# A change to a kernel

A Trainium2 kernel in raw Bass. Each change is traced through the code before it is run; then its result is given, and at the end why.

## The inputs

The reference program's inputs, by name, type and shape:

~~~text
x: float32 [3125, 256]
src: int32 [100000]
dst: int32 [100000]
edge_weight: float32 [100000]
L0_gnn_W: float32 [2, 256, 256]
L0_gnn_attn_l: float32 [2, 256]
L0_gnn_attn_r: float32 [2, 256]
L0_gnn_bias: float32 [2, 256]
L0_ffn_Wg: float32 [256, 8]
L0_ffn_bg: float32 [8]
L0_ffn_W1: float32 [8, 256, 512]
L0_ffn_b1: float32 [8, 512]
L0_ffn_W2: float32 [8, 512, 256]
L0_ffn_b2: float32 [8, 256]
L1_ffn_W_gat: float32 [256, 16]
L1_ffn_att_src: float32 [4, 4]
L1_ffn_att_dst: float32 [4, 4]
L1_ffn_b_gat: float32 [16]
L1_ffn_ln_gamma: float32 [16]
L1_ffn_ln_beta: float32 [16]
L1_ffn_W1: float32 [4, 256, 512]
L1_ffn_b1: float32 [4, 512]
L1_ffn_W2: float32 [4, 512, 256]
L1_ffn_b2: float32 [4, 256]
L1_ffn_edge_index: int32 [2, 65536]
L2_gnn_W_nb: float32 [256, 256]
L2_gnn_b_nb: float32 [256]
L2_gnn_W_self: float32 [256, 256]
L2_gnn_b_self: float32 [256]
L2_ffn_router_w1: float32 [256, 128]
L2_ffn_router_b1: float32 [128]
L2_ffn_router_w2: float32 [128, 6]
L2_ffn_router_b2: float32 [6]
L2_ffn_expert_w1: float32 [6, 256, 256]
L2_ffn_expert_b1: float32 [6, 256]
L2_ffn_expert_w2: float32 [6, 256, 256]
L2_ffn_expert_b2: float32 [6, 256]
L2_ffn_expert_w3: float32 [6, 256, 256]
L2_ffn_expert_b3: float32 [6, 256]
L3_gnn_W: float32 [256, 8, 32]
L3_gnn_att_src: float32 [8, 32]
L3_gnn_att_dst: float32 [8, 32]
L3_gnn_bias: float32 [256]
L3_ffn_router_w: float32 [8, 256]
L3_ffn_w1: float32 [8, 256, 256]
L3_ffn_b1: float32 [8, 256]
L3_ffn_w2: float32 [8, 256, 256]
L3_ffn_b2: float32 [8, 256]
~~~

## The kernel

This version passes the check below. Parts that the changes do not touch are left out, as marked.

~~~python
from contextlib import ExitStack, contextmanager
import concourse.bass as bass
from concourse import mybir
ALU = mybir.AluOpType
ACT = mybir.ActivationFunctionType
F32 = mybir.dt.float32
I32 = mybir.dt.int32
BF16 = mybir.dt.bfloat16
U32 = mybir.dt.uint32
AX = mybir.AxisListType.X
P = 128
D = 256
KT = D // P
LN_EPS = 1e-5
SLOPE = 0.2
U = 5
SLOTS = 8
DIGITS = 4
RING = 8
WIDE = 8 * SLOTS
HALO = 64
ENTRY = WIDE + SLOTS
# ... lines 23 to 31 left out
class Stage:
    def __init__(self, nc, name):
        self.nc, self.name = nc, name
        self.stack = ExitStack()
        self.sems = []
    def sb(self, name, shape, dt=F32):
        return self.stack.enter_context(self.nc.sbuf_tensor(f"{self.name}_{name}", shape, dt))
    def sem(self, name):
        s = self.nc.alloc_semaphore(f"{self.name}_{name}")
        self.sems.append(s)
        return s
@contextmanager
def stage(nc, name):
    st = Stage(nc, name)
    yield st
# ... lines 47 to 52 stand in the diff
    def __call__(self, ins):
        self.n += 1
        ins.then_inc(self.sem, 1)
        self.eng.wait_ge(self.sem, self.n)
    def add(self, ins):
        self.n += 1
        ins.then_inc(self.sem, 1)
    def join(self):
        self.eng.wait_ge(self.sem, self.n)
# ... lines 62 to 64 left out
def when(eng, c, sem, value):
    eng.wait_ge(sem, value)
    eng.sem_inc(c.passed, 1)
class Graph:
    def __init__(self, nc, c, tag, dst, src, edges, F, hist, table, base_row, entries):
        self.tag, self.dst, self.src, self.edges, self.F, self.hist = tag, dst, src, edges, F, hist
        self.table, self.base_row, self.entries = table, base_row, entries
        self.whole = edges // F
        self.rest = edges - self.whole * F
        self.even = self.whole - self.whole % 16
        self.parts = [(lo, hi) for lo, hi in ((0, self.even), (self.even, self.whole)) if hi > lo]
        self.loads = len(self.parts) + (1 if self.rest else 0)
        self.rounds = F // (2 * hist)
        assert self.rounds * 2 * hist == F
        self.last_entry = entries.shape[0] - 1
        self.blocks = table.shape[0] // (P * SLOTS)
        self.trash = self.blocks - c.NT - SLOTS
        self.chunks = -(-edges // WIDE)
        self.keys = nc.dram_tensor(f"{tag}_keys", (1, P * c.NT), F32, kind="Internal").ap()
        self.ranked = nc.dram_tensor(f"{tag}_ranked", (P * c.NT, 4), I32, kind="Internal").ap()
    def allot(self, st, NT):
        sb = lambda n, shape, dt=F32: st.sb(f"{self.tag}_{n}", shape, dt)
        sem = lambda n: st.sem(f"{self.tag}_{n}")
# ... lines 88 to 101 left out
        self.shift, self.shift_i, self.held = sb("shift", [P, NT]), sb("shift_i", [P, NT], I32), sb("held", [P, NT])
        self.moved = sb("moved", [P, SLOTS, NT])
        self.values = sb("values", [P, P, self.hist], BF16)
        self.chain, self.loaded, self.cleared = sem("chain"), sem("loaded"), sem("cleared")
# ... lines 106 to 111 left out
def build_graphs(nc, c, m, g, weight, weights_main, wide_row, setting, x):
    NT = c.NT
    HALF = 7
    FLIP = (2, 7)
    F, FG = m.F, g.F
# ... lines 117 to 119 left out
    first, second = (nc.dram_tensor(f"main_{n}", (P * F + HALO, 2), I32, kind="Internal").ap() for n in ("first", "second"))
    ranks = nc.dram_tensor("gate_ranks", (P * NT, 1), I32, kind="Internal").ap()
    with stage(nc, "graphs") as st:
        sb, sem = st.sb, st.sem
# ... lines 124 to 173 left out
        with nc.Block() as block:
            @block.scalar
            def _(act):
                def signs_of(s, lo):
# ... lines 178 to 182 left out
                    for t in range(lo, NT):
                        if t > lo:
                            act.wait_ge(s.signed, t - lo)
                        act.activation(signs[:, :], s.key_all[:, 0:NT * P], ACT.Sign, bias=s.against[:, t:t + 1],
                                       accum_out=s.rank[:, t:t + 1]).then_inc(s.signed, 1)
                    act.wait_ge(s.signed, NT - lo)
# ... lines 189 to 204 left out
            def _(sp):
                def rows_of(s, tile, ap):
                    for lo, hi in s.parts:
                        sp.dma_start(tile[lo:hi, :], ap[lo * s.F:hi * s.F].rearrange("(p f) -> p f", f=s.F)).then_inc(s.loaded, 16)
                    if s.rest:
                        sp.dma_start(tile[s.whole:s.whole + 1, 0:s.rest],
                                     ap[s.whole * s.F:s.edges].rearrange("(a f) -> a f", a=1)).then_inc(s.loaded, 16)
# ... lines 212 to 215 left out
                sp.dma_start(before_i[1:1 + behind, :], m.dst[0:behind * F].rearrange("(p f) -> p f", f=F)[:, F - 1:F],
                             allow_slow_non_contiguous=True).then_inc(m.loaded, 16)
# ... lines 218 to 280 left out
            def _(dve):
# ... lines 282 to 295 left out
                def sort_rows():
# ... lines 297 to 308 left out
                    held, spare_keys = sorted_in
                    size = 2
                    while size < FG:
                        j = size // 2
                        while j:
# ... lines 314 to 320 left out
                            held, spare_keys = spare_keys, held
# ... lines 322 to 324 left out
                def sort_across(held, spare_keys):
                    ch = g.ch
                    pairs = lambda j, y: (lambda tile: tile.rearrange("p (i two r) -> p i two r", two=2, r=j)[:, :, y, :])
                    for k in range(8):
                        ch(dve.tensor_scalar(held, held, sign[:, k:k + 1], None, ALU.mult))
                        for back in range(2):
# ... lines 331 to 336 left out
                            while j:
# ... lines 338 to 343 left out
                                held, spare_keys = spare_keys, held
# ... lines 345 to 518 left out
                def fill(s, ways):
                    ch, row, held, scan, left, dest, spare, chunk_f = s.ch, s.row, s.held, s.scan, s.left, s.dest, s.spare, s.chunk_f
# ... lines 521 to 567 left out
                dve.wait_ge(m.loaded, 16 * (3 * m.loads + 1))
# ... lines 569 to 574 left out
                dve.wait_ge(g.loaded, 16 * 2 * g.loads)
# ... lines 576 to 647 left out
            def _(pool):
# ... lines 649 to 698 left out
                pool.wait_ge(ranks_in, 16)
                for t in range(NT):
                    pool.indirect_dma_start(
                        out=c.place[:, t:t + 1], out_offset=None, in_=ranks[:, :],
                        in_offset=bass.IndirectOffsetOnAxis(ap=c.node[:, t:t + 1].bitcast(U32), axis=0),
                        bounds_check=last_node, oob_is_err=False).then_inc(placed, 16)
# ... lines 705 to 711 stand in the diff
    V = H if lead else 0
    row_width = 2 * D if xn_rows else width + H + (1 if lead else 0) + (H if place is not None else 0)
    row_out = D if xn_rows else width + H + (H if place is not None else 0)
    by_vector = row_bias is not None
    copied_rows = rows is not None and not by_vector
    vector_reads = bool(attend) or neighbours is not None or scores is not None or add or by_vector
    with stage(nc, name) as st:
        sb, sem = st.sb, st.sem
        w = ready if ready is not None else sb("w", [P, KT, N])
# ... lines 721 to 723 left out
        out_rows = sb("rows", [P, c.NT, row_width]) if rows is not None and kept_rows is None else None
# ... lines 725 to 729 left out
        bias_all = sb("bias", [P, N]) if bias is not None else None
        row_bias_all = sb("row_bias", [P, V + width]) if by_vector else None
        if hidden:
            w1 = sb("w1", [P, KT, P])
            b1 = sb("b1", [P, 1])
            hid = sb("hid", [P, U, P])
        chain_sem, loaded, weighed, flipped_w = (sem(n) for n in ("chain", "loaded", "weighed", "flipped_w"))
# ... lines 737 to 770 left out
        if by_vector:
            loads.append((row_bias_all[:, V:V + width], row_bias.rearrange("(o n) -> o n", o=1).broadcast_to([P, width])))
        if hidden:
            loads.append((w1[:, :, :], hidden[0].rearrange("(k p) n -> p k n", p=P)))
            loads.append((b1[:, :], hidden[1].rearrange("(p o) -> p o", o=1)))
        with nc.Block() as block:
            @block.sync
            def _(sp):
# ... lines 779 to 784 stand in the diff
                        sp.wait_ge(evacuated, (i + 1) * U)
                        sp.dma_start(own[i * (U * P):(i + 1) * (U * P), 0:row_width].rearrange("(j p) w -> p j w", p=P),
                                     out_rows[:, i * U:(i + 1) * U, :]).then_inc(stored, 16)
                    sp.wait_ge(stored, 16 * NB)
                if xn_to is not None:
                    for i in range(NB):
                        sp.wait_ge(normed, i + 1)
                        sp.dma_start(xn_to[i * (U * P):(i + 1) * (U * P), :].rearrange("(j p) d -> p j d", p=P),
# ... lines 793 to 795 left out
            def _(dve):
                ch = Chain(dve, chain_sem)
# ... lines 798 to 818 left out
                def weigh():
                    if loads:
                        dve.wait_ge(loaded, 16 * len(loads))
# ... lines 822 to 872 left out
            def _(pe):
# ... lines 874 to 909 left out
                if transposed:
                    pe.wait_ge(loaded, 16 * len(loads))
# ... lines 912 to 923 left out
            def _(act):
# ... lines 925 to 939 left out
                def products_out(i):
                    if hidden:
                        for j in range(U):
                            act.wait_ge(hidden_in, i * U + j + 1)
                            act.activation(hid[:, j, :], ps[:, 3 + j, 0:P], ACT.Relu, bias=b1[:, :]).then_inc(hidden_out, 1)
# ... lines 945 to 959 left out
            def _(pool):
# ... lines 961 to 976 left out
                pool.wait_ge(spread, (16 if place is None else 32) * c.NT)
def count_neighbours(nc, c, name, table, base_row, counts):
    PAIRS, HI, SUBS = (c.NT + 1) // 2, c.NT, 8
    J = P // SUBS
    HALF, PIECES = SUBS // 2, 5
# ... lines 982 to 986 left out
    with stage(nc, name) as st:
        sb, sem = st.sb, st.sem
# ... lines 989 to 993 left out
        lo, hi, values = sb("lo", [P, 2, P, J], BF16), sb("hi", [P, 2, HI, J], BF16), sb("values", [P, P, J], BF16)
        held = sb("held", [P, 2, HI, 2 * P])
# ... lines 996 to 1000 left out
        chain_sem, sized, spread, known = (sem(n) for n in ("chain", "sized", "spread", "known"))
# ... lines 1002 to 1011 left out
        def fetch(eng, tile, landed, i, k, units):
            for par in range(2):
                b = eng.value_load(base_row[0:1, bass.ds(i * 2 + par, 1)], min_val=0, max_val=blocks - 2 * UNITS)
                at = (b + k * UNITS) % units
                eng.dma_start(tile[:, par, :].rearrange("p (u s) -> p u s", s=SLOTS),
                              table[bass.ds(at * (P * SLOTS), P * WIDE), 0].rearrange("(u p s) -> p u s", p=P, s=SLOTS)).then_inc(landed, 16)
# ... lines 1018 to 1028 left out
        with nc.Block() as block:
            @block.sync
            def _(sp):
# ... lines 1032 to 1043 left out
                with sp.Fori(0, trips_n) as e:
                    when(sp, c, added_x, e + 1)
                    i = sp.value_load(where_i[0:1, 0:1], min_val=0, max_val=PAIRS - 1)
                    with sp.Fori(0, trips_h) as h:
                        rows, block = piece(i, h)
                        sp.dma_start(rows, block).then_inc(stored_x, 16)
# ... lines 1050 to 1053 left out
            def _(pool):
# ... lines 1055 to 1060 left out
                with pool.Fori(0, trips_n) as e:
# ... lines 1062 to 1066 left out
                    with pool.Fori(0, trips_h) as h:
                        rows, block = piece(i, h)
                        pool.dma_start(block, rows).then_inc(held_x_in, 16)
# ... lines 1070 to 1236 left out
def attend_dense(nc, c, name, counts, rows, own_rows, out, clear):
    RW = D + 2
    HI, G, Q = c.NT, 2, 5
    QH, W = HI // Q, G * P
    NG = (c.NT + G - 1) // G
    LAST, COLS = c.NT - (NG - 1) * G, NG * G
# ... lines 1243 to 1247 left out
        sb, sem = st.sb, st.sem
        all_rows = sb("all_rows", [P, HI, RW])
        held = sb("held", [P, 2, HI, W])
# ... lines 1251 to 1255 left out
        upper, lower, top = (sb(n, [P, 1]) for n in ("upper", "lower", "top"))
        er, z, m, self_w, self_low = (sb(n, [P, COLS]) for n in ("er", "z", "m", "self_w", "self_low"))
        factors = sb("factors", [P, 6, COLS])
        den, ref = sb("den", [P, COLS]), sb("ref", [P, COLS])
        has, now, rden = (sb(n, [P, G]) for n in ("has", "now", "rden"))
        fade, mix = sb("fade", [P, 2, G]), sb("mix", [P, 2, G])
        warmed, warm = sb("warmed", [P, 1]), sem("warm")
        chain_sem, cleared, loaded, known = (sem(n) for n in ("chain", "cleared", "loaded", "known"))
# ... lines 1264 to 1271 left out
        own = own_rows[:, :].rearrange("p (t w) -> p t w", w=RW)
# ... lines 1273 to 1487 left out
                def join(b, g, q):
                    n = b * NG + g
                    when(dve, c, lifted, n * Q + (q + 1))
                    if q not in BY_VECTOR:
                        dve.tensor_tensor(chunk(q), chunk(q), low_of(n * Q + q), ALU.max).then_inc(joined, 1)
                        return
                    when(dve, c, multiplied, n * Q + (q + 1))
                    for h in range(QH):
                        at = q * QH + h
                        ins = dve.scalar_tensor_tensor(w[:, at, :], spread_too(n), factors[:, A, at:at + 1], low_at(n * Q + q, h), ALU.mult, ALU.max)
                    ins.then_inc(joined, 1)
# ... lines 1499 to 1567 left out
def attend_features(nc, c, name, counts, base_row, rows, own, neighbours, out):
    HI, G, Q = c.NT, 2, 5
    QH, W = HI // Q, G * P
    NG = (c.NT + G - 1) // G
    whole, ST = c.N // P, 3 * D
    SPAN, EXACT, PARTS = 60.0, 256, 3
    assert HI == Q * QH and KT == 2
    state = nc.dram_tensor(f"{name}_state", (NG * G * P, ST), F32, kind="Internal").ap()
    with stage(nc, name) as st:
        sb, sem = st.sb, st.sem
        table = sb("table", [P, PARTS, HI, 2 * D], BF16)
        whole_rows = sb("whole_rows", [P, QH, 2 * D])
        held, count = sb("held", [P, 2, QH * W]), sb("count", [P, HI, W], BF16)
# ... lines 1581 to 1589 left out
        top, scale, whole_sum, has = sb("top", [P, G, D]), sb("scale", [P, G, D]), sb("sums", [P, G, 2 * D]), sb("has", [P, G, D])
# ... lines 1591 to 1594 left out
        chain_sem, cleared, begun, known = (sem(n) for n in ("chain", "cleared", "begun", "known"))
# ... lines 1596 to 1598 left out
        apart, raised, ready, multiplied = (sem(n) for n in ("apart", "raised", "ready", "multiplied"))
# ... lines 1600 to 1868 left out
def attend_heads_beside_experts(nc, c, name, table, base_row, rows, H, bias, tiny, router, w_in, b_in, w_out, b_out, out):
    DH = D // H
    VW = H * (DH + 1)
    RW = D + H
    HALF = SLOTS // 2
    E, HT = w_in.shape[0], w_in.shape[2] // P
    G = 4
# ... lines 1876 to 1879 left out
    with stage(nc, name) as st:
        sb, sem = st.sb, st.sem
# ... lines 1882 to 1885 left out
        top, rden = sb("top", [P, H]), sb("rden", [P, H])
        acc, flat = sb("acc", [P, H, DH + 1]), sb("flat", [P, D])
        bias_all = sb("bias", [P, D])
        w1, w2, wr = sb("w1", [P, E, KT, HT * P]), sb("w2", [P, E, HT, D]), sb("wr", [P, KT, E])
        b1, b2 = sb("b1", [P, E, HT]), sb("b2", [E, D])
# ... lines 1891 to 1897 left out
        chain_sem, loaded, weights_in, arrived = (sem(n) for n in ("chain", "loaded", "weights_in", "arrived"))
# ... lines 1899 to 1904 left out
        product, hidden, used, added, stored = (sem(n) for n in ("product", "hidden", "used", "added", "stored"))
# ... lines 1906 to 1909 left out
        def tiles(eng, tile, step):
            def attend(t, *halves):
                b0 = eng.value_load(base_row[0:1, bass.ds(t, 1)], min_val=0, max_val=blocks - 2)
                b1 = eng.value_load(base_row[0:1, bass.ds(t + 1, 1)], min_val=2, max_val=blocks - 1)
# ... lines 1914 to 1934 left out
        with nc.Block() as block:
            @block.sync
            def _(sp):
                total = sp.value_load(base_row[0:1, c.NT:c.NT + 1], min_val=1, max_val=blocks - 2 * RING)
                def load(b, a):
                    sp.dma_start(idx[:, a, :], table[bass.ds(b * (P * SLOTS), P * SLOTS), 0].rearrange(
                        "(p s) -> p s", s=SLOTS)).then_inc(idx_in[a], 16)
                for a in range(RING):
                    load(a, a)
                sp.dma_start(bias_all[:, :], bias.rearrange("(o n) -> o n", o=1).broadcast_to([P, D])).then_inc(loaded, 16)
                with nc.allow_non_contiguous_dma(reason="biases, one column per block"):
                    sp.dma_start(w1[:, :, :, :], w_in.rearrange("e (k p) n -> p e k n", p=P)).then_inc(weights_in, 16)
                    sp.dma_start(w2[:, :, :, :], w_out.rearrange("e (k p) n -> p e k n", p=P)).then_inc(weights_in, 16)
                    for k in range(KT):
                        sp.dma_start(wr[:, k, :], router[:, k, :]).then_inc(weights_in, 16)
                    for x in range(E):
                        sp.dma_start(b1[:, x, :], b_in[x, :].rearrange("(k p) -> p k", p=P)).then_inc(weights_in, 16)
                    sp.dma_start(b2[:, :], b_out).then_inc(weights_in, 16)
                with sp.Fori(0, (total + (RING - 1)) // RING) as q:
                    for a in range(RING):
                        when(sp, c, gathered[a], (q + 1) * (16 * SLOTS))
                        sp.sem_inc(arrived, 1)
# ... lines 1957 to 1981 left out
            def _(act):
# ... lines 1983 to 1985 left out
                act.sem_inc(hidden, HT)
                act.wait_ge(weights_in, 16 * n_loads)
# ... lines 1988 to 1997 left out
                def gelus(turn, x, size):
                    when(act, c, used, turn + 1)
                    for m in range(HT):
                        when(act, c, product, turn * HT + (m + 1))
                        act.activation(h[:, x % 2, m, 0:size * P], ps[:, m, 0:size * P], ACT.Gelu,
                                       bias=b1[:, x, m:m + 1]).then_inc(hidden, 1)
# ... lines 2004 to 2023 left out
            def _(pe):
                pe.sem_inc(used, 2)
                pe.wait_ge(weights_in, 16 * n_loads)
# ... lines 2027 to 2037 left out
                def scores(g, size):
# ... lines 2039 to 2083 left out
            def _(dve):
                ch = Chain(dve, chain_sem)
# ... lines 2086 to 2091 left out
                dve.wait_ge(loaded, 16)
# ... lines 2093 to 2095 left out
                def edges(t, b, opening):
                    ch.restart()
                    when(dve, c, arrived, b + 1)
                    scores = buffer(b)[:, :, D:RW]
# ... lines 2100 to 2112 left out
                    for y in range(2):
                        lo, hi = y * HALF, (y + 1) * HALF
                        dve.tensor_tensor(valued_of(b)[:, lo:hi, :, 0:DH], buffer(b)[:, lo:hi, 0:D].rearrange("p s (h d) -> p s h d", h=H),
                                          p[:, lo:hi, :].unsqueeze(3).broadcast_to([P, HALF, H, DH]), ALU.mult).then_inc(valued, 1)
                    ch.join()
                def add_sums(b):
                    rows = valued_of(b + 1)
# ... lines 2120 to 2213 left out
                def step(k, g, size):
# ... lines 2215 to 2218 left out
                        normal_rows(g, size)
                    if k == 3:
                        gate_of(g, size)
                    if k == 7:
                        add_biases(g, size)
                    if 4 <= k < 4 + E:
# ... lines 2225 to 2235 stand in the diff
    blocks = table.shape[0] // (P * SLOTS)
    assert E * turns < c.NT and HT == 4
    by_gate = nc.dram_tensor(f"{name}_by_gate", (c.NT * P, VW), F32, kind="Internal").ap()
    with stage(nc, name) as st:
# ... lines 2240 to 2264 stand in the diff
        def buffer(b, lo, hi):
            return got[:, bass.ds((b % RING) * (SLOTS * RW), SLOTS * RW)].rearrange("p (s w) -> p s w", w=RW)[:, :, lo:hi]
        with nc.Block() as block:
# ... lines 2268 to 2285 stand in the diff
                        sp.sem_inc(arrived, 1)
                        load(q * RING + (RING + a), a)
                for a in range(RING):
                    when(sp, c, idx_in[a], ((total + (RING - 1)) // RING + 1) * 16)
                sp.wait_ge(closed, 1)
                sp.dma_start(by_gate.rearrange("(t p) w -> p t w", p=P), found[:, :].rearrange("p (t w) -> p t w", w=VW)).then_inc(kept, 16)
            @block.gpsimd
            def _(pool):
# ... lines 2294 to 2306 left out
                pool.wait_ge(kept, 16)
                for t in range(c.NT):
                    pool.indirect_dma_start(
                        out=agg[:, t * VW:(t + 1) * VW], out_offset=None, in_=by_gate[:, :],
                        in_offset=bass.IndirectOffsetOnAxis(ap=place[:, t:t + 1].bitcast(U32), axis=0),
                        bounds_check=last_place, oob_is_err=False).then_inc(placed, 16)
# ... lines 2313 to 2319 stand in the diff
                        for q, (lo, hi) in enumerate(HALVES):
                            for k in range(KT):
                                ins = pe.matmul(ps[:, 2 * (m % 2) + q, 0:(hi - lo) * P], w1[:, x, k, m * P:(m + 1) * P],
                                                xt[:, bass.ds(i * C + lo, hi - lo), k, :], start=(k == 0), stop=(k == KT - 1))
                        ins.then_inc(product, 1)
                def outputs(x, turn, half):
# ... lines 2326 to 2339 left out
                        outputs(x, turn, 1)
            @block.scalar
            def _(act):
                act.sem_inc(hidden, 2)
                act.sem_inc(used, 2)
                act.sem_inc(y_out, 32)
# ... lines 2346 to 2353 stand in the diff
                    b0 = act.value_load(base_row[0:1, bass.ds(t, 1)], min_val=0, max_val=blocks - 2)
                    b1 = act.value_load(base_row[0:1, bass.ds(t + 1, 1)], min_val=2, max_val=blocks - 1)
                    exponentials(b0)
                    at(0)
# ... lines 2358 to 2364 stand in the diff
                        when(act, c, product, turn * HT + (m + 1))
                        for q, (lo, hi) in enumerate(HALVES):
                            ins = act.activation(h[:, m, lo * P:hi * P], ps[:, 2 * (m % 2) + q, 0:(hi - lo) * P], ACT.Gelu,
                                                 bias=b1_sb[:, x, m:m + 1])
                        ins.then_inc(hidden, 1)
                def store(turn):
                    when(act, c, emptied, turn + 2)
                    y_of = y_sb[:, bass.ds(turn % 2, 1), :, :].rearrange("p o c d -> p (o c) d")
                    act.dma_start(y_rows[bass.ds(turn * (C * P), C * P), :].rearrange("(j p) d -> p j d", p=P), y_of).then_inc(y_out, 16)
                def beside(x, turn, before):
                    def at(half):
                        gelus(x, turn, half)
                        if half == 1 and before:
                            store(turn - 1)
                    return at
                for x in range(E):
# ... lines 2381 to 2386 left out
                attend_tile(last, lambda half: store(last - 1) if half == 1 else None)
                with act.Fori(last + 1, c.NT) as t:
                    attend_tile(t, lambda half: None)
                act.wait_ge(y_out, 32 + 16 * E * turns)
            @block.vector
            def _(dve):
# ... lines 2393 to 2407 stand in the diff
                    when(dve, c, y_out, turn * 16 + 16)
                    for q in range(3):
                        n = min(2, C - 2 * q)
                        ch.add(dve.tensor_tensor(y_sb[:, bass.ds(turn % 2, 1), 2 * q:2 * q + n, :].rearrange("p o c d -> p (o c) d"),
                                                 ps[:, 4 + q, 0:n * D].rearrange("p (c d) -> p c d", d=D),
                                                 b2[:, x, :].unsqueeze(1).broadcast_to([P, n, D]), ALU.add))
                    ch.join()
# ... lines 2415 to 2433 stand in the diff
                        ch(dve.tensor_tensor(d[:, :, :], e[:, :, :], top[:, :].unsqueeze(1).broadcast_to([P, SLOTS + 1, H]), ALU.subtract))
                        dve.sem_inc(shifted, 1)
                        ch(dve.tensor_copy(e[:, SLOTS, :], top[:, :]))
                        when(dve, c, weighed, b + 1)
                        ch.add(dve.tensor_tensor(
                            v[:, :, :].rearrange("p s (h d) -> p s h d", h=H),
                            buffer(b, 0, VW).rearrange("p s (h d) -> p s h d", h=H),
                            p[:, 0:SLOTS, :].unsqueeze(3).broadcast_to([P, SLOTS, H, DH]), ALU.mult))
                        ch.add(dve.tensor_tensor(by_head(acc), by_head(acc), spread(p[:, SLOTS, :]), ALU.mult))
                        ch.join()
                        dve.sem_inc(freed, 1)
# ... lines 2445 to 2451 left out
                    b1 = dve.value_load(base_row[0:1, bass.ds(t + 1, 1)], min_val=2, max_val=blocks - 1)
# ... lines 2453 to 2469 left out
def combine(nc, c, name, y, E):
    C = U
    turns = c.NT // C
    DEEP = 4
    with stage(nc, name) as st:
        sb, sem = st.sb, st.sem
        y_sb = [sb(f"y_{a}", [P, C, D]) for a in range(DEEP)]
        landed, freed = [sem(f"landed_{a}") for a in range(DEEP)], sem("freed")
        chain_sem = sem("chain")
        assert E == DEEP
        with nc.Block() as block:
            def load(eng, i, a):
                when(eng, c, freed, i * DEEP + (a + 1))
                eng.dma_start(y_sb[a][:, :, :], y[a, bass.ds(i * (C * P), C * P), :].rearrange("(j p) d -> p j d", p=P)).then_inc(landed[a], 16)
# ... lines 2484 to 2494 left out
            def _(dve):
                ch = Chain(dve, chain_sem)
                dve.sem_inc(freed, DEEP)
                with dve.Fori(0, turns) as i:
                    ch.restart()
                    for a in range(DEEP):
# ... lines 2501 to 2506 left out
                        dve.sem_inc(freed, 1)
                ch.restart()
class WeightRows:
    def __init__(self, st, c, setting, t, room=ENTRY):
        sb = st.sb
        self.c, self.set, self.t = c, setting, t
        self.raw, self.raw_w = sb("set_raw", [P, ENTRY], I32), sb("set_raw_w", [P, room], I32)
        self.limit = sb("set_limit", [1, 1], I32)
        self.at_now, self.w_now = sb("set_at_now", [P, 4]), sb("set_w_now", [P, 4])
        self.at, self.at_i = sb("set_at", [P, 1]), sb("set_at_i", [P, 1], I32)
        self.off, self.hi = sb("set_off", [P, 1]), sb("set_hi", [P, 1])
        self.src, self.keep, self.none = sb("set_src", [P, room]), sb("set_keep", [P, ENTRY]), sb("set_none", [P, ENTRY])
        self.mask = sb("set_mask", [P, 4, D])
        self.asked, self.entries_in = st.sem("set_asked"), st.sem("set_entries_in")
        self.last = setting.entries.shape[0] - 1
        self.chunks = setting.entries.shape[0] // SLOTS + 1
# ... lines 2523 to 2543 left out
    def next_rows(self, dve, ch, b):
        c, t, none, keep, hi = self.c, self.t, self.none, self.keep, self.hi
# ... lines 2546 to 2571 left out
    def place(self, dve, ch):
# ... lines 2573 to 2591 left out
def gate(nc, c, name, E, mode, agg=None, gamma=None, beta=None):
    NT = c.NT
    with stage(nc, name) as st:
        sb, sem = st.sb, st.sem
        s, t1, oh1, oh2 = (sb(n, [P, NT, E]) for n in ("s", "t1", "oh1", "oh2"))
        m1, m2, i1, u, z, w1, w2 = (sb(n, [P, NT]) for n in ("m1", "m2", "i1", "u", "z", "w1", "w2"))
        chain_sem, shifted, exped, loaded = sem("chain"), sem("shifted"), sem("exped"), sem("loaded")
        if agg is not None:
            W = 16
# ... lines 2601 to 2606 left out
        with nc.Block() as block:
            @block.sync
            def _(sp):
                if agg is not None:
                    for tile, v in ((gam, gamma), (bet, beta)):
                        sp.dma_start(tile[:, :], v.rearrange("(o n) -> o n", o=1).broadcast_to([P, 16])).then_inc(loaded, 16)
            @block.vector
            def _(dve):
                ch = Chain(dve, chain_sem)
                if agg is not None:
# ... lines 2617 to 2629 left out
                    dve.wait_ge(loaded, 32)
# ... lines 2631 to 2690 left out
def route_experts(nc, c, name, E, two_softmax, func, layers, routed, done, setting=None):
    inner, (w_last, b_last) = layers[:-1], layers[-1]
    C = 2
    W = C * P
    NT, NL = c.NT, len(inner)
    sizes = [w.shape[2] // P for w, _ in inner]
    at_layer = [sum(sizes[:l]) for l in range(NL)]
    HT, per_turn = sizes[-1], sum(sizes)
    NB = NT // U
    most = (2 * NT * P + E * (W - 1)) // W
    Q, PART, HI = 2 * NT, 10, C * (most + 1)
    span = most + 2 - (-(NT * P) // W)
    PARTS, EACH = Q // PART, -(-ENTRY // (2 * NT * P // W))
    assert per_turn == 4 and NT * E <= 512 and PARTS * PART == Q and 2 * HI <= 512 and Q <= P and HI <= P
    with stage(nc, name) as st:
        sb, sem = st.sb, st.sem
        s, t1, oh1, oh2, both, rank, cum_a, cum_b = (sb(n, [P, NT, E]) for n in ("s", "t1", "oh1", "oh2", "both", "rank", "cum_a", "cum_b"))
        m1, m2, i1, u, z, w1, w2 = (sb(n, [P, NT]) for n in ("m1", "m2", "i1", "u", "z", "share_1", "share_2"))
# ... lines 2709 to 2720 left out
        to, none, later = (sb(n, [P, HI]) for n in ("to", "none", "later"))
# ... lines 2722 to 2725 left out
        chain_sem, loaded, shifted, exped = (sem(n) for n in ("chain", "loaded", "shifted", "exped"))
        masked, counted, placed = (sem(n) for n in ("masked", "counted", "placed"))
        marked, scaled, joined, pointed, finished = (sem(n) for n in ("marked", "scaled", "joined", "pointed", "finished"))
        xin_in, flipped, copied, product, hidden = (sem(n) for n in ("xin_in", "flipped", "copied", "product", "hidden"))
# ... lines 2730 to 2740 left out
        flat = lambda ap: ap.rearrange("p t e -> p (t e)")
# ... lines 2742 to 2751 left out
        with nc.Block() as block:
            @block.sync
            def _(sp):
                with nc.allow_non_contiguous_dma(reason="biases, one column per block"):
                    for l, (wl, bl) in enumerate(inner):
                        sp.dma_start(w[l][:, :, :, :], wl.rearrange("e (k p) n -> p e k n", p=P)).then_inc(loaded, 16)
                        for e in range(E):
                            sp.dma_start(b[l][:, e, :], bl[e, :].rearrange("(k p) -> p k", p=P)).then_inc(loaded, 16)
                    sp.dma_start(wl_sb[:, :, :, :], w_last.rearrange("e (k p) n -> p e k n", p=P)).then_inc(loaded, 16)
                    for e in range(E):
                        sp.dma_start(b_sb[:, e, :], b_last[e, :].rearrange("(o n) -> o n", o=1).broadcast_to([P, D])).then_inc(loaded, 16)
# ... lines 2763 to 2796 left out
            def _(act):
# ... lines 2798 to 2810 left out
                act.wait_ge(loaded, 16 * n_loads)
                def body(e, turn):
                    for l in range(NL):
                        for m in range(sizes[l]):
                            q = at_layer[l] + m
                            when(act, c, product, turn * per_turn + (q + 1))
                            act.activation(h[l][:, m, :], ps[:, q, 0:W], func, bias=b[l][:, e, m:m + 1]).then_inc(hidden, 1)
# ... lines 2818 to 2823 left out
            def _(pe):
                pe.wait_ge(masked, 1)
                pe.matmul(ps[:, 7, 0:NT * E], c.before[:, :], flat(both[:, :, :]), start=True, stop=True)
                pe.matmul(ps[:, 6, 0:NT * E], c.ones[:, :], flat(both[:, :, :]), start=True, stop=True).then_inc(counted, 1)
# ... lines 2828 to 2862 left out
                pe.wait_ge(loaded, 16 * n_loads)
# ... lines 2864 to 2872 left out
            def _(dve):
                ch = Chain(dve, chain_sem)
# ... lines 2875 to 2984 left out
                dve.wait_ge(loaded, 16 * n_loads)
# ... lines 2986 to 3004 left out
def gnn_transformer_kernel(nc, a, out):
    c = Core()
    c.N = a["x"].shape[0]
    c.NT = -(-c.N // P)
    NT = c.NT
    rows_of = lambda w: nc.dram_tensor(f"rows_{w}_{nc.next_id()}", (c.N, w), F32, kind="Internal").ap()
    own_of = lambda w: nc.dram_tensor(f"own_{w}_{nc.next_id()}", (NT * P, w), F32, kind="Internal").ap()
    def blocks_of(edges):
        return -(-edges // SLOTS) + 3 * NT + 2 * RING + 5 * SLOTS
    with ExitStack() as ctx:
        def sb(name, shape, dt=F32):
            return ctx.enter_context(nc.sbuf_tensor(name, shape, dt))
# ... lines 3017 to 3021 left out
        agg = sb("agg", [P, NT * 16])
        wmat = sb("wmat", [P, KT, D])
        c.ident, c.before, c.ones = sb("ident", [P, P]), sb("before", [P, P]), sb("ones", [P, P])
        c.iota, iota_i = sb("iota", [P, D]), sb("iota_i", [P, D], I32)
        base_main, base_gate = sb("base_main", [1, NT + 1], I32), sb("base_gate", [1, NT + 1], I32)
        c.psum = ctx.enter_context(nc.psum_tensor("ps", [P, 8, 512], F32))
        c.passed = nc.alloc_semaphore("passed")
        E_main, E_gate = a["src"].shape[0], a["L1_ffn_edge_index"].shape[1]
        c.node, c.place = sb("node", [P, NT], I32), sb("place", [P, NT], I32)
# ... lines 3031 to 3035 left out
        table_gate = nc.dram_tensor("table_gate", (blocks_of(E_gate) * P * SLOTS, 1), I32, kind="Internal").ap()
        routed = nc.dram_tensor("routed", (NT * P, D), F32, kind="Internal").ap()
        done = nc.dram_tensor("done", (2 * NT * P, D), F32, kind="Internal").ap()
        setting = Core()
        setting.wide_row, setting.wmat, setting.wt = wide_row, wmat, sb("wt", [P, KT, D])
        F_main, F_gate = 784, 512
        entries_of = lambda name, F: nc.dram_tensor(name, (P * F // SLOTS, ENTRY), I32, kind="Internal").ap()
# ... lines 3043 to 3069 left out
        by_block = lambda w: w.rearrange("(k p) n -> p k n", p=P)
        count_neighbours(nc, c, "count", table_main, base_main, counts)
        for l in range(2):
            rows = rows_of(D + 2)
            with nc.sbuf_tensor(f"own_rows_{l}", [P, NT * (D + 2)], F32) as own_rows:
                prepare(nc, c, f"l0p{l}", c.xt if l else c.x, by_block(a["L0_gnn_W"][l]), D, norm=(l == 0), rectify=(l == 1),
                        attend=(1, a["L0_gnn_attn_l"][l], a["L0_gnn_attn_r"][l]), rows=rows, lead=True, kept_rows=own_rows,
                        row_bias=a["L0_gnn_bias"][l])
                attend_dense(nc, c, f"l0a{l}", counts, rows, own_rows, c.xt, l == 0)
# ... lines 3079 to 3092 stand in the diff
        prepare(nc, c, "l2p", c.x, (a["L2_gnn_W_self"], a["L2_gnn_W_nb"]), 2 * D, transposed=True,
                bias=[(0, a["L2_gnn_b_self"]), (D, a["L2_gnn_b_nb"])], rows=rows, own=own, xn_rows=True, neighbours=c.xt)
        attend_features(nc, c, "l2a", counts, base_main, rows, own, c.xt, c.x)
        prepare(nc, c, "l2f", c.x, a["L2_ffn_router_w2"], 6, bias=[(0, a["L2_ffn_router_b2"])],
                hidden=(a["L2_ffn_router_w1"], a["L2_ffn_router_b1"]), scores=c.lg, keep_xn=True, xn_to=routed)
        route_experts(nc, c, "l2e", 6, True, ACT.Relu, [(a["L2_ffn_expert_w1"], a["L2_ffn_expert_b1"]),
                                                  (a["L2_ffn_expert_w2"], a["L2_ffn_expert_b2"]),
                                                  (a["L2_ffn_expert_w3"], a["L2_ffn_expert_b3"])], routed, done)
        rows = rows_of(D + 8)
        prepare(nc, c, "l3p", c.x, a["L3_gnn_W"].rearrange("(k p) h d -> p k (h d)", p=P), D,
                attend=(8, flat(a["L3_gnn_att_src"]), flat(a["L3_gnn_att_dst"])), rows=rows)
# ... lines 3104 to 3121 left out
~~~

## The check

Each version is built for the chip and then run in the instruction-level simulator with its race detector on. The run must end, and the outputs must be finite and agree with the reference within bounds. A version can fail by a data race, a semaphore race, a deadlock, NaN or inf, wrong values, a read of memory that it has not written, or a refusal by the build. The simulator fills memory that was never written with NaN and refuses most reads of bytes that still belong to an earlier tile.

## Change 1, to the kernel above

~~~diff
--- before.py
+++ after.py
@@ -47,6 +47,22 @@
     st.stack.close()
     nc.clear_and_free_semaphores(st.sems)
     nc.all_engine_barrier()
+class Ahead:
+    def __init__(self, nc, stack, name, w_in, b_in, w_out, b_out):
+        self.E, self.HT = w_in.shape[0], w_in.shape[2] // P
+        E, HT = self.E, self.HT
+        sb = lambda n, shape: stack.enter_context(nc.sbuf_tensor(f"{name}_{n}", shape, F32))
+        self.w1, self.w2 = sb("w1", [P, E, KT, HT * P]), sb("w2", [P, E, HT, D])
+        self.b1, self.b2 = sb("b1", [P, E, HT]), sb("b2", [P, E, D])
+        self.landed, self.count = nc.alloc_semaphore(f"{name}_landed"), 3 + E
+        self.sources = (w_in, b_in, w_out, b_out)
+    def load(self, sp):
+        w_in, b_in, w_out, b_out = self.sources
+        sp.dma_start(self.w1[:, :, :, :], w_in.rearrange("e (k p) n -> p e k n", p=P)).then_inc(self.landed, 16)
+        sp.dma_start(self.w2[:, :, :, :], w_out.rearrange("e (k p) n -> p e k n", p=P)).then_inc(self.landed, 16)
+        for x in range(self.E):
+            sp.dma_start(self.b1[:, x, :], b_in[x, :].rearrange("(k p) -> p k", p=P)).then_inc(self.landed, 16)
+        sp.dma_start(self.b2[:, :, :], b_out.rearrange("(o e) n -> o e n", o=1).broadcast_to([P, self.E, D])).then_inc(self.landed, 16)
 class Chain:
     def __init__(self, eng, sem):
         self.eng, self.sem, self.n = eng, sem, 0
@@ -705,7 +721,7 @@
                 pool.wait_ge(loaded_x, 16 * NT)
                 pool.wait_ge(placed, 16 * NT)
 def prepare(nc, c, name, src, weights, width, norm=True, bias=None, attend=None, transposed=False,
-            hidden=None, rows=None, own=None, xn_rows=False, scores=None, neighbours=None, keep_xt=False, add=False, ready=None, lead=False, place=None, kept_rows=None, keep_xn=False, row_bias=None, rectify=False, plus=None, xn_to=None):
+            hidden=None, rows=None, own=None, xn_rows=False, scores=None, neighbours=None, keep_xt=False, add=False, ready=None, lead=False, place=None, kept_rows=None, keep_xn=False, row_bias=None, rectify=False, plus=None, xn_to=None, ahead=None):
     NB = c.NT // U
     H = attend[0] if attend else 0
     N = width + 2 * H
@@ -779,6 +795,8 @@
                 with nc.allow_non_contiguous_dma(reason="small weights, loaded once"):
                     for tile, source in loads:
                         sp.dma_start(tile, source).then_inc(loaded, 16)
+                    if ahead is not None:
+                        ahead.load(sp)
                 if own is not None and place is None:
                     for i in range(NB):
                         sp.wait_ge(normed, i + 1)
@@ -2225,11 +2243,11 @@
                         adds(g, k - 4, size)
                 tiles(dve, tile, step)
                 ch.restart()
-def attend_beside_experts(nc, c, name, table, base_row, rows, own_rows, bias, tiny, place, agg, w_in, b_in, w_out, b_out, y):
+def attend_beside_experts(nc, c, name, table, base_row, rows, own_rows, bias, tiny, place, agg, ahead, y):
     H, DH = 4, 4
     VW = H * DH
     RW = VW + 2 * H
-    E, HT = w_in.shape[0], w_in.shape[2] // P
+    E, HT = ahead.E, ahead.HT
     C = U
     HALVES = ((0, 3), (3, 5))
     turns = c.NT // C
@@ -2240,25 +2258,23 @@
         sb, sem = st.sb, st.sem
         idx = sb("idx", [P, RING, SLOTS], I32)
         got = sb("got", [P, RING * SLOTS * RW])
-        self_rows = sb("self_rows", [P, 2 * RW])
+        self_all, ref_all = sb("self_all", [P, c.NT, RW]), sb("ref_all", [P, c.NT, H])
+        init_all = sb("init_all", [P, c.NT, H + VW])
         e, d, p = (sb(n, [P, SLOTS + 1, H]) for n in ("e", "d", "p"))
         v = sb("v", [P, SLOTS, VW])
-        top, rden, er_of = sb("top", [P, H]), sb("rden", [P, H]), sb("er_of", [P, H])
+        top, rden = sb("top", [P, H]), sb("rden", [P, H])
         both, part = sb("both", [P, H + VW]), sb("part", [P, VW])
         den, acc = both[:, 0:H], both[:, H:H + VW]
         bias_all = sb("bias", [P, VW])
         found = sb("found", [P, c.NT * VW])
-        w1, w2 = sb("w1", [P, E, KT, HT * P]), sb("w2", [P, E, HT, D])
-        b1_sb, b2 = sb("b1", [P, E, HT]), sb("b2", [P, E, D])
+        w1, w2, b1_sb, b2, weights_in = ahead.w1, ahead.w2, ahead.b1, ahead.b2, ahead.landed
         h, y_sb = sb("h", [P, HT, C * P]), sb("y_sb", [P, 2, C, D])
-        chain_sem, loaded, weights_in, arrived, freed = (sem(n) for n in ("chain", "loaded", "weights_in", "arrived", "freed"))
-        self_in, self_free = sem("self_in"), sem("self_free")
+        chain_sem, loaded, arrived, freed = (sem(n) for n in ("chain", "loaded", "arrived", "freed"))
         idx_in = [sem(f"idx_in_{a}") for a in range(RING)]
         gathered = [sem(f"got_{a}") for a in range(RING)]
         warmed, warm = sb("warmed", [P, 1]), sem("warm")
         shifted, weighed, closed, kept, placed = (sem(n) for n in ("shifted", "weighed", "closed", "kept", "placed"))
         product, hidden, used, emptied, y_out = (sem(n) for n in ("product", "hidden", "used", "emptied", "y_out"))
-        b2_in = sem("b2_in")
         ps = c.psum
         xt = c.xt[:, :].rearrange("p (t k n) -> p t k n", k=KT, n=P)
         y_rows = y.rearrange("e r d -> (e r) d")
@@ -2268,18 +2284,13 @@
             @block.sync
             def _(sp):
                 sp.dma_start(bias_all[:, :], bias.rearrange("(o n) -> o n", o=1).broadcast_to([P, VW])).then_inc(loaded, 16)
+                sp.dma_start(self_all[:, :, :], own_rows.rearrange("(t p) w -> p t w", p=P)).then_inc(loaded, 16)
                 total = sp.value_load(base_row[0:1, c.NT:c.NT + 1], min_val=1, max_val=blocks - 2 * RING)
                 def load(b, a):
                     sp.dma_start(idx[:, a, :], table[bass.ds(b * (P * SLOTS), P * SLOTS), 0].rearrange(
                         "(p s) -> p s", s=SLOTS)).then_inc(idx_in[a], 16)
                 for a in range(RING):
                     load(a, a)
-                with nc.allow_non_contiguous_dma(reason="biases, one column per block"):
-                    sp.dma_start(w1[:, :, :, :], w_in.rearrange("e (k p) n -> p e k n", p=P)).then_inc(weights_in, 16)
-                    sp.dma_start(w2[:, :, :, :], w_out.rearrange("e (k p) n -> p e k n", p=P)).then_inc(weights_in, 16)
-                    for x in range(E):
-                        sp.dma_start(b1_sb[:, x, :], b_in[x, :].rearrange("(k p) -> p k", p=P)).then_inc(weights_in, 16)
-                    sp.dma_start(b2[:, :, :], b_out.rearrange("(o e) n -> o e n", o=1).broadcast_to([P, E, D])).then_inc(b2_in, 16)
                 with sp.Fori(0, (total + (RING - 1)) // RING) as q:
                     for a in range(RING):
                         when(sp, c, gathered[a], (q + 1) * (16 * SLOTS))
@@ -2313,7 +2324,7 @@
                 pool.wait_ge(placed, 16 * c.NT)
             @block.tensor
             def _(pe):
-                pe.wait_ge(weights_in, 16 * (2 + E))
+                pe.wait_ge(weights_in, 16 * ahead.count)
                 def products(x, i, turn, half):
                     for m in (2 * half, 2 * half + 1):
                         when(pe, c, hidden, turn * HT + (m + 1))
@@ -2346,8 +2357,6 @@
                 act.wait_ge(warm, 1)
                 act.activation(warmed[:, :], warmed[:, :], ACT.Exp)
                 def attend_tile(t, at):
-                    when(act, c, self_free, t + 1)
-                    act.dma_start(self_rows[:, bass.ds((t % 2) * RW, RW)], own_rows[bass.ds(t * P, P), 0:RW]).then_inc(self_in, 16)
                     def exponentials(b):
                         when(act, c, shifted, b + 1)
                         act.activation(p[:, :, :], d[:, :, :], ACT.Exp).then_inc(weighed, 1)
@@ -2358,7 +2367,6 @@
                     with act.Fori(b0 + 1, b1) as b:
                         exponentials(b)
                     at(1)
-                    when(act, c, self_in, (t + 1) * 16)
                 def gelus(x, turn, half):
                     when(act, c, used, turn * 2 + (half + 1))
                     for m in (2 * half, 2 * half + 1):
@@ -2393,15 +2401,19 @@
                 ch = Chain(dve, chain_sem)
                 dve.memset(warmed[:, :], 0.0).then_inc(warm, 1)
                 ch(dve.memset(got[:, :], FLOOR))
-                dve.sem_inc(self_free, 2)
                 dve.sem_inc(freed, RING)
                 dve.sem_inc(emptied, 1)
-                dve.wait_ge(loaded, 16)
+                dve.wait_ge(loaded, 16 * 2)
+                dve.wait_ge(weights_in, 16 * ahead.count)
                 ch.restart()
+                own_el, own_er, own_h = self_all[:, :, VW:VW + H], self_all[:, :, VW + H:RW], self_all[:, :, 0:VW]
+                ch.add(dve.tensor_tensor(ref_all[:, :, :], own_el, own_er, ALU.add))
+                ch.add(dve.memset(init_all[:, :, 0:H], 1.0))
+                ch.add(dve.tensor_copy(init_all[:, :, H:H + VW], own_h))
+                ch.join()
+                ch(dve.scalar_tensor_tensor(ref_all[:, :, :], ref_all[:, :, :], SLOPE, ref_all[:, :, :], ALU.mult, ALU.max))
                 by_head = lambda ap: ap.rearrange("p (h d) -> p h d", h=H)
                 spread = lambda ap: ap.unsqueeze(2).broadcast_to([P, H, DH])
-                own = lambda t, lo, hi: self_rows[:, bass.ds((t % 2) * RW + lo, hi - lo)]
-                dve.wait_ge(b2_in, 16)
                 def empty(x, turn):
                     ch.restart()
                     when(dve, c, used, turn * 2 + 4)
@@ -2415,19 +2427,16 @@
                     dve.sem_inc(emptied, 1)
                 def tile(t, beside):
                     ch.restart()
-                    when(dve, c, self_in, (t + 1) * 16)
-                    ch.add(dve.tensor_copy(er_of[:, :], own(t, VW + H, RW)))
-                    ch(dve.tensor_tensor(top[:, :], own(t, VW, VW + H), own(t, VW + H, RW), ALU.add))
-                    ch.add(dve.scalar_tensor_tensor(e[:, SLOTS, :], top[:, :], SLOPE, top[:, :], ALU.mult, ALU.max))
-                    ch.add(dve.memset(den, 1.0))
-                    ch.add(dve.tensor_copy(acc, own(t, 0, VW)))
-                    ch.join()
-                    dve.sem_inc(self_free, 1)
+                    at_t = bass.ds(t, 1)
+                    er_of = self_all[:, at_t, VW + H:RW]
+                    ch.add(dve.tensor_copy(e[:, SLOTS:SLOTS + 1, :], ref_all[:, at_t, :]))
+                    ch.add(dve.tensor_copy(both[:, :].unsqueeze(1), init_all[:, at_t, :]))
+                    ch.join()
                     def edges(b):
                         ch.restart()
                         when(dve, c, arrived, b + 1)
                         scores = buffer(b, VW, VW + H)
-                        ch(dve.tensor_tensor(e[:, 0:SLOTS, :], scores, er_of[:, :].unsqueeze(1).broadcast_to([P, SLOTS, H]), ALU.add))
+                        ch(dve.tensor_tensor(e[:, 0:SLOTS, :], scores, er_of.broadcast_to([P, SLOTS, H]), ALU.add))
                         ch.add(dve.tensor_scalar(scores, e[:, 0:SLOTS, :], 0.0, FLOOR, ALU.mult, ALU.add))
                         ch(dve.scalar_tensor_tensor(e[:, 0:SLOTS, :], e[:, 0:SLOTS, :], SLOPE, e[:, 0:SLOTS, :], ALU.mult, ALU.max))
                         ch(dve.tensor_reduce(top[:, :], e[:, :, :].rearrange("p s h -> p h s"), AX, ALU.max))
@@ -3079,14 +3088,15 @@
         prepare(nc, c, "l0f", c.x, by_block(a["L0_ffn_Wg"]), 8, plus=c.xt, bias=[(0, a["L0_ffn_bg"])], scores=c.lg, keep_xn=True, xn_to=routed)
         route_experts(nc, c, "l0e", 8, False, ACT.Gelu, [(a["L0_ffn_W1"], a["L0_ffn_b1"]), (a["L0_ffn_W2"], a["L0_ffn_b2"])], routed, done,
                       setting=setting)
-        prepare(nc, c, "l1p", c.x, None, D, ready=wmat, add=True)
+        y = nc.dram_tensor("l1_y", (4, NT * P, D), F32, kind="Internal").ap()
         rows, own = rows_of(16 + 8), own_of(16 + 8)
         flat = lambda v: v.rearrange("h d -> (h d)")
-        prepare(nc, c, "l1f", c.x, by_block(a["L1_ffn_W_gat"]), 16,
-                attend=(4, flat(a["L1_ffn_att_src"]), flat(a["L1_ffn_att_dst"])), rows=rows, own=own, keep_xt=True, place=c.place)
-        y = nc.dram_tensor("l1_y", (4, NT * P, D), F32, kind="Internal").ap()
-        attend_beside_experts(nc, c, "l1a", table_gate, base_gate, rows, own, a["L1_ffn_b_gat"], 1e-16, c.place, agg,
-                              a["L1_ffn_W1"], a["L1_ffn_b1"], a["L1_ffn_W2"], a["L1_ffn_b2"], y)
+        with ExitStack() as held:
+            ahead = Ahead(nc, held, "l1w", a["L1_ffn_W1"], a["L1_ffn_b1"], a["L1_ffn_W2"], a["L1_ffn_b2"])
+            prepare(nc, c, "l1p", c.x, None, D, ready=wmat, add=True, ahead=ahead)
+            prepare(nc, c, "l1f", c.x, by_block(a["L1_ffn_W_gat"]), 16,
+                    attend=(4, flat(a["L1_ffn_att_src"]), flat(a["L1_ffn_att_dst"])), rows=rows, own=own, keep_xt=True, place=c.place)
+            attend_beside_experts(nc, c, "l1a", table_gate, base_gate, rows, own, a["L1_ffn_b_gat"], 1e-16, c.place, agg, ahead, y)
         gate(nc, c, "l1g", 4, "softmax", agg=agg, gamma=a["L1_ffn_ln_gamma"], beta=a["L1_ffn_ln_beta"])
         combine(nc, c, "l1e", y, 4)
         rows, own = rows_of(2 * D), own_of(2 * D)
~~~

### Trace

1. The diff, hunk by hunk.
 - New class `Ahead`: SBUF `w1`, `w2`, `b1`, `b2`; semaphore `landed`; `count` = 3 + E; `load(sp)`.
 - `prepare` gains `ahead=None`; its sync block calls `ahead.load(sp)` after its own loads.
 - `attend_beside_experts` takes `ahead` in place of four weights; E and HT come from it.
 - Tiles: `self_rows` and `er_of` go; `self_all`, `ref_all`, `init_all` come; weights alias `ahead`. Semaphores `self_in`, `self_free`, `b2_in` go.
 - Sync: one DMA fills `self_all` and raises `loaded`; weight loads leave.
 - PE: the wait becomes `16 * ahead.count`.
 - ACT: the per-tile `self_rows` DMA and two waits go.
 - DVE setup: waits on `loaded` 32 and the weights; computes `ref_all` and `init_all`.
 - DVE `tile`: two copies from these; `er_of` becomes a slice of `self_all`.
 - Top level: an `ExitStack` holds `ahead` over `l1p`, `l1f`, `l1a`; `y` moves up.

2. The weight count. `load` issues w1, w2, E copies of b1, and b2. From the `l1a` call and `l1_y` of 4, E = 4, so there are 2 + 4 + 1 = 7 DMAs and 112 increments. `count` = 3 + 4 = 7, and both waits are for 112. Each waits for the full total, so no partial completion can meet it; the Trainium skill's DMA page warns that smaller values tell nothing about which bytes landed. The count agrees.

3. Does `landed` survive the stages it crosses? It comes from `nc.alloc_semaphore` directly and is not appended to any `st.sems`, so `nc.clear_and_free_semaphores(st.sems)` at the end of `l1p` and `l1f` does not clear it. It is raised in one place only, since just the `l1p` call passes `ahead`. It is never freed, like `passed`, and nobody waits on it after `l1a`. It stays at 112 harmlessly.

4. Can the early DMAs hit memory still in use? `Ahead` allocates after `route_experts` "l0e" closed its stage, which ends in `nc.all_engine_barrier()`. The tiles are entered on `held` before the stages of `l1p`, `l1f`, `l1a`, and `held` closes after the last, so nesting is last-in first-out and no stage tile overlaps them. A DMA still in flight at the end of `l1p` writes bytes that nobody else owns. The suspicion closes on the scope of `held`.

5. Who reads each weight, and behind what? PE reads w1 and w2 after its wait for 112. DVE reads b2 in `empty` after its own wait for 112, which replaces `b2_in`. ACT reads `b1_sb` in `gelus` with no printed wait on the weights, but each such read follows `when(act, c, product, ...)`, and PE raises `product` on matmuls issued after its wait. At turn 0, m = 0, `product` 1 needs a matmul, which needs 112. The b1 bytes precede the read by that chain.

6. Space. Per partition w1 = 4·2·512·4 = 16,384 bytes, w2 = 4·4·256·4 = 16,384, b1 = 64, b2 = 4,096: 36,928 bytes, now also live during two `prepare` calls. In `l1a` they were already allocated; growth there is about NT·(24 + 4 + 20)·4 bytes less 208, some 4.6 KB at the NT of 25. The prepare total cannot be formed from the printed lines. `attend_dense`, which passes, holds `all_rows` of NT·258·4, `held` of 2·NT·256·4 and `own_rows` of NT·258·4 besides `c.x`; at NT = 25 that is over 100 KB of stage data, while the small-width `prepare` calls print nothing of that size. No overflow is shown.

7. `self_all`. The source is `own`, (NT·P, 24), and RW = 16 + 8 = 24; `"(t p) w -> p t w"` gives [P, NT, 24], the tile's shape, with contiguous 24-element runs. The removed loads read rows t·P to t·P+P for every tile, columns 0:24: the same bytes in total, so no row is newly read. The writer is the pool scatter of `l1f`, closed by `pool.wait_ge(spread, ... 32) * c.NT)` and the stage's barrier. `loaded` now gets bias and self rows, 32, and DVE waits for 32. The printed lines contain no other waiter on it.

8. DVE setup. After `ch.restart()`: add `ref_all` = el + er (chain 1), memset of `init_all` columns 0:4 (2), copy of h into 4:20 (3), then `join` waits for 3. `scalar_tensor_tensor` then reads and writes `ref_all` in place, waiting for 4. The Trainium skill's Vector page says program order does not make a same-engine read-after-write safe; the `join` stands between the add and the in-place op, and the call form waits after it. Columns 0:4 and 4:20 cover all 20. The inputs share the same start quadrant.

9. DVE `tile`. For t = 0, a middle t and NT − 1, `bass.ds(t, 1)` picks row t of NT. `e[:, SLOTS:SLOTS+1, :]` is [P,1,4], as is `ref_all[:, at_t, :]`; `both[:, :].unsqueeze(1)` is [P,1,20], as is the slice of `init_all`. `den` is 0:4 and gets 1.0; `acc` is 4:20 and gets h. The old code made the same values: leaky(el + er) through `top`, 1.0, and h. Both adds are joined before `edges`.

10. Does losing `top` in `tile` matter? `edges` writes `top` by `tensor_reduce` before subtracting, so its first reader sees a fresh value. `e[:, SLOTS, :]` is set by the copy. The values match for the first block and later ones.

11. `er_of.broadcast_to([P, SLOTS, H])`: [P,1,4] spread over 8 slots, as the old unsqueeze did. `scores` also has a run-time offset, so the add takes two such operands; `valued_of(b)` and `buffer(b)` in the heads stage already form such an instruction. `self_all` is never rewritten, so no WAR replaces the removed `er_of`.

12. What did the removed ACT waits protect? `self_free` and `self_in` governed only the two-slot `self_rows`. ACT's p and d remain held by `shifted` and `weighed`: block b needs `shifted` b + 1, and DVE waits `weighed` b + 1 before it uses p. On DVE, `when(dve, c, self_in, ...)` ordered the slot's data only. Could the new copies overtake the previous tile's readers of `both`? The old memset and copy into `den` and `acc` also followed a `restart`, but behind the wait on `top`. The tile's closing lines are left out, so that end cannot be shown; the printed `edges` joins its acc ops before `freed`.

13. Deadlock. DVE now waits at its start for weights issued in `l1p`, independent of any engine in `l1a`, and for two sync DMAs issued before any sync wait. `freed` and `emptied` are raised before these waits. ACT starts with credits in `hidden`, `used` and `y_out`. No cycle forms.

14. Weighing. Nothing printed fails. The riskiest new access is DVE's per-tile read of `self_all`, `ref_all` and `init_all`, closed by `dve.wait_ge(loaded, 16 * 2)` and the chain waits; next comes the weights' life across stages, closed by `held` and the wait for 112. Remaining doubt is space in `prepare` and the unseen tile end. The forecast is a pass.

Verdict before the run: it passes the check (chance of passing: 85 in 100).

### Result

The version failed with a semaphore race.

~~~text
SemaphoreRace: DVE (I-15664) waits for semaphore $132 l1a_y_out >= 48, which can be met by Activation (I-14997) (incremented it to 48) and also by Activation (I-14997) (incremented it to 64): on hardware the wait may pass after either.
~~~

## Trying a fix

DVE's wait in `empty`, `when(dve, c, y_out, turn * 16 + 16)`, is for 48 at turn 2: the credit of 32 plus the 16 of `store(0)`. `store(1)` raises the count to 64; it follows `emptied` 3, hence only `empty(1)`, and is ordered neither after that wait nor after `store(0)` landing. Before the change, the next `self_rows` DMA followed `store(0)` on ACT's queue; DVE waited for its `self_in` and ACT then for `shifted`, which likely ordered the two stores. Removing that DMA and its DVE wait set the fault off; step 12 missed this role. On the chip, `store(1)`'s engines may fill the count while `store(0)` still reads its `y_sb` slot. One cure is for each store to follow its predecessor's completion. A wait in `store` covers every call, including `store(last - 1)`, without restoring the tile loads.

~~~diff
--- before.py
+++ after.py
@@ -2378,4 +2378,5 @@
                 def store(turn):
                     when(act, c, emptied, turn + 2)
+                    when(act, c, y_out, turn * 16 + 32)
                     y_of = y_sb[:, bass.ds(turn % 2, 1), :, :].rearrange("p o c d -> p (o c) d")
                     act.dma_start(y_rows[bass.ds(turn * (C * P), C * P), :].rearrange("(j p) d -> p j d", p=P), y_of).then_inc(y_out, 16)
~~~

Before `store(turn)`, exactly 32 + 16·turn increments of `y_out` have been issued, so the new wait counts all of them and the store's own 16 come after it. The raise to 64 then follows the one to 48. At turn 0 ACT's own credit suffices; later waits need only a DMA already issued, so no cycle forms. No space is added. Doubt remains over another order that the removed loads gave, the unseen tile end and space in `prepare`, hence a likely pass. Chance of passing: 86 in 100.

The patched version passed the check.

The run confirms that the reported race is gone and that no second fault appears in the simulator; the patched version was not run on a chip. It cures the fault and keeps the whole change. What it gives up, against the failed version, is the overlap of two `y_out` stores: ACT now waits for the previous store to land before it issues the next. The account of the order before the change rests partly on left-out lines, as its "likely" admits.

## Why change 1 failed

The deciding rule, from the Trainium skill's DMA page, is that the engines of a DMA finish independently, so two DMAs in flight on one semaphore make an intermediate total ambiguous.

For a `>=` wait on a semaphore that DMAs raise by 16 each, such an increment that the wait did not count is safe only if it is ordered after that wait or after the increments counted. Before the change the `self_rows` DMA, through `self_in` and likely `shifted`, supplied the second order.

The trace in hindsight. Step 12 went wrong: it held that "`self_free` and `self_in` governed only the two-slot `self_rows`" and that the DVE wait "ordered the slot's data only". It asked what memory the removed waits guarded, not which other DMAs on ACT their completion also ordered. It never visited `store` or the `y_out` wait in `empty`, though both are printed.

Step 2 cited the warning about partial totals but applied it only to the weights' semaphore, which is awaited in full. Asking of `y_out` whether its waits are for the full total would have led to `store`. Step 14's "Nothing printed fails" is therefore false. The counts in steps 2, 6 and 7 stand: 7 DMAs and 112, 36,928 bytes, `RW` 24. The patched version leaves the lines of those steps as they were.

To carry over. When a change removes a per-iteration DMA together with its waits, recheck each remaining DMA stream that they may have ordered and whose semaphore is awaited at an intermediate total: whether every increment that the wait does not count is still ordered after the wait, or after the increments that it counts.
